# A change to a kernel

A Trainium2 kernel in raw Bass. Each change is traced through the code before it is run; then its result is given, and at the end why.

## The inputs

The reference program's inputs, by name, type and shape:

~~~text
L0_attn_x: float32 [4, 512, 128]
L0_attn_Wq: float32 [128, 128]
L0_attn_bq: float32 [128]
L0_attn_Wk: float32 [2, 128, 128]
L0_attn_bk: float32 [2, 128]
L0_attn_Wv: float32 [2, 128, 128]
L0_attn_bv: float32 [2, 128]
L0_attn_Wo: float32 [128, 128]
L0_attn_bo: float32 [128]
L0_attn_ln_g: float32 [128]
L0_attn_ln_b: float32 [128]
L0_ffn_gate_w: float32 [32, 128]
L0_ffn_gate_bias: float32 [32]
L0_ffn_expert_gate: float32 [32, 64, 128]
L0_ffn_expert_up: float32 [32, 64, 128]
L0_ffn_expert_down: float32 [32, 128, 64]
L0_ffn_shared_gate: float32 [128, 128]
L0_ffn_shared_up: float32 [128, 128]
L0_ffn_shared_down: float32 [128, 128]
L1_attn_W_up: float32 [128, 128]
L1_attn_W_v: float32 [128, 128]
L1_attn_W_proj: float32 [128, 128]
L1_attn_identity: float32 [128]
L1_attn_W_scan_raw: float32 [128, 128]
L1_ffn_gate_w: float32 [8, 128]
L1_ffn_gate_b: float32 [8]
L1_ffn_w1: float32 [8, 128, 512]
L1_ffn_b1: float32 [8, 512]
L1_ffn_w2: float32 [8, 512, 128]
L1_ffn_b2: float32 [8, 128]
~~~

## The kernel

This version passes the check below. Parts that the changes do not touch are left out, as marked.

~~~python
from contextlib import ExitStack
import numpy as np
import concourse.bass as bass
from concourse import mybir
F32 = mybir.dt.float32
BF16 = mybir.dt.bfloat16
F32R = mybir.dt.float32r
ALU = mybir.AluOpType
ACT = mybir.ActivationFunctionType
AX_X = mybir.AxisListType.X
P = 128
B, N = 4, 512
TB = N // P
NT = B * TB
E0, I0 = 32, 64
PAIRS = E0 * I0 // P
GROUPS, GE = 4, 8
TOP0 = 8
E1, H1 = 8, 512
HC = H1 // P
HEADS, HD = 16, 8
LANES, LD = 4, 32
LEVELS = 9
PAD = N // 2
LN_EPS = 1e-5
RMS_EPS = 1e-8
ROUTED = 2.5
FAR = -2.0 ** 127
EXP_LN = "natural_log_exp_and_others"
SHARED = 23500
POLAR = [(8.51425808, -25.281576, 18.7673094), (4.2570752, -3.16016629, 0.586476766),
# ... lines 32 to 36 left out
POLAR_PER_BATCH = len(POLAR) // B
POLAR_AT = 5
BQ, LN_G, LN_B, IDENTITY, BK = 0, 1, 2, 3, 4
N_COLS = 6
BV, BO = 0, 2 * P
N_ROWS = 3 * P
UNITS = PAIRS + 1
RING = 3
def item(n):
    return B + n
def downs(n):
    return n // PAIRS * UNITS + 1 + n % PAIRS + 1
def after(engine, semaphore, value):
    if not isinstance(value, int) or value > 0:
        engine.wait_ge(semaphore, value)
def build(nc, x_d, cols_d, rows_d, gate0_bias_d, gate1_bias_d, attn_w_d, gate0_d, wg_d, wu_d, wd_d,
          scan_raw_d, l1_w_d, gate1_d, w1_d, b1_d, w2_d, b2_d, out_d):
    ctx = ExitStack()
    with ctx:
        def sb(name, shape, dt=F32):
            return ctx.enter_context(nc.sbuf_tensor(name, shape, dt))
        def sem(name):
            return ctx.enter_context(nc.semaphore(name))
        shared = sb("shared", [P, SHARED])
        used = {0: 0, 1: 0}
        def carve(layer, shape):
            size = int(np.prod(shape[1:]))
            v = shared[:, used[layer]:used[layer] + size]
            used[layer] += size
            assert used[layer] <= SHARED
            dims = "abcdef"[:len(shape) - 1]
            if len(dims) > 1:
                v = v.rearrange(f"p ({' '.join(dims)}) -> p {' '.join(dims)}", **dict(zip(dims, shape[1:])))
            return v
        bank = [ctx.enter_context(nc.psum_tensor(f"bank{k}", [P, 512], F32)) for k in range(8)]
        G, U, GB, AT, Y, MISC = (0, 1), (2, 3), 4, 5, 6, 7
# ... lines 73 to 78 left out
        l1_w = sb("l1_w", [P, 3, P])
# ... lines 80 to 82 left out
        b2 = sb("b2", [E1, P])
# ... lines 84 to 87 left out
        xnT = sb("xnT", [P, B * N])
        xn1 = sb("xn1", [P, TB, P])
        state_ext = sb("state_ext", [P, B, TB + 1, P])
        x_tok = state_ext[:, :, 1:]
# ... lines 92 to 169 left out
        gate1 = sb("gate1", [P, NT, E1])
        left_tok = sb("left_tok", [P, B, TB, P])
        def at(start, shape):
            used[1] = start
            return carve(1, shape)
        mix = at(768, [P, 2, TB, LANES, LANES, LD])
        mix2 = at(5120, [P, 2, TB, LANES, 2, LD])
# ... lines 177 to 183 left out
        HT = NT // 2
        ecmp = at(13716, [P, HT, E1, E1])
        lsub = carve(1, [P, HT, E1])
        lexp = carve(1, [P, HT, E1])
        erank = carve(1, [P, HT, E1])
        emask = carve(1, [P, HT, E1])
        probs1 = carve(1, [P, HT, E1])
        z_sq = at(15268, [P, 2, TB, LANES, LD + 1])
        hT = at(16804, [P, HC, N])
        gate1T = at(16804, [P, B * N])[0:E1]
        acc = at(18852, [P, NT, P])
        qvT = at(7296, [P, B, N])
        v1T = at(16804, [P, B, N])
        score = bank[6][:, 0:2 * TB * LANES * LANES].rearrange("p (a j l m) -> p a j l m", a=2, j=TB, l=LANES)
        smax = sb("smax", [P, 2, TB, LANES])
        ssum = sb("ssum", [P, 2, TB, LANES])
        z_ms = sb("z_ms", [P, 2, TB, LANES])
        z_ln = sb("z_ln", [P, 2, TB, LANES])
        z_r = sb("z_r", [P, 2, TB, LANES])
        UP = (3, 4, 5, 3)
        FREE = (3, 4, 5, 7)
        S = {}
        def s(name):
            if name not in S:
                S[name] = sem(name)
            return S[name]
        for name in (
# ... lines 211 to 217 left out
            "at_pow s_mul s_done polar_ai_done polar_a_mm polar_gx_cp polar_ab_done polar_a2_mm polar_b_done "
            "polar_x_mm polar_x_cp l1_stat l1_var l1_pow l1_norm x1T_mm x1T_cp log1_mm log1_cp lsub_done "
            "lexp_done gate1_done g1T_mm g1T_cp acc_mm uptok_mm ld_identity ld_left0 ld_left1 ld_left2 ld_left3 state_mm sumT_cp "
            "left_tok_cp sum_done prod_done last_prod score_done smax_done ssub_done sexp_done ssum_done v_mm "
            "mix_done mix2_done z_done zsq_done zms_done zln_done "
            "zr_done zn_done xtok_done ffn_up ffn_relu ffn_down ffn_gated ffn_acc qT_mm v1_mm "
            "v1_cp qv_done yp_mm gl1_done o_mul o_done route1_step acc_done  ecmp_zero "
        ).split():
            s(name)
        block = ctx.enter_context(nc.Block())
        LD_ATTN, LD_L1 = 16 * 3, 16 * 5
        IDENT_READY, CONSTS = 3, 6
        @block.sync
        def _(sp):
            xv = x_d.rearrange("b (j p) c -> p b j c", p=P)
            for b in range(B):
                sp.dma_start(x[:, b * TB:(b + 1) * TB, :], xv[:, b]).then_inc(s(f"ld_x{b}"), 16)
            sp.dma_start(gate0_w[:], gate0_d).then_inc(s("ld_gate0"), 16)
            sp.dma_start(gate0_bias[:], gate0_bias_d.partition_broadcast(P)).then_inc(s("ld_gate0"), 16)
            sp.dma_start(wg[:, 0], wg_d[:, 0]).then_inc(s("ld_first"), 16)
            sp.dma_start(wu[:, 0], wu_d[:, 0]).then_inc(s("ld_first"), 16)
            sp.dma_start(polar_x[:], scan_raw_d).then_inc(s("ld_scan"), 16)
            sp.dma_start(wg[:, 1:5], wg_d[:, 1:5]).then_inc(s("ld_next"), 16)
            sp.dma_start(wu[:, 1:5], wu_d[:, 1:5]).then_inc(s("ld_next"), 16)
            sp.dma_start(attn_w[:], attn_w_d).then_inc(s("ld_attn"), 16)
            sp.dma_start(cols[:], cols_d).then_inc(s("ld_attn"), 16)
            sp.dma_start(rows[:], rows_d[0:N_ROWS].partition_broadcast(P)).then_inc(s("ld_attn"), 16)
            sp.dma_start(wg[:, 5:], wg_d[:, 5:]).then_inc(s("ld_wg"), 16)
            sp.dma_start(wu[:, 5:], wu_d[:, 5:]).then_inc(s("ld_wu"), 16)
            sp.dma_start(wd[:], wd_d).then_inc(s("ld_wd"), 16)
            sp.dma_start(l1_w[:], l1_w_d).then_inc(s("ld_l1"), 16)
            sp.dma_start(gate1_w[:], gate1_d).then_inc(s("ld_l1"), 16)
            sp.dma_start(gate1_bias[:], gate1_bias_d.partition_broadcast(P)).then_inc(s("ld_l1"), 16)
            sp.dma_start(b1[:], b1_d).then_inc(s("ld_l1"), 16)
            for b in range(B):
                sp.dma_start(state_ext[:, b, 0], rows_d[3 * P:4 * P].partition_broadcast(P)).then_inc(s("ld_identity"), 16)
            sp.dma_start(b2[:], b2_d).then_inc(s("ld_l1"), 16)
            sp.dma_start(w2[:, 0], w2_d[:, 0]).then_inc(s("ld_w2_0"), 16)
            sp.wait_ge(s("w_lo_done"), 10)
            sp.dma_start(w1, w1_d.rearrange("e p (u m) h -> p e u m h", m=2)).then_inc(s("ld_w1"), 16)
            def shift(k):
                b, d = k % B, 1 << k // B
                sp.wait_ge(s("xtok_done"), k + 1)
                if d == 1:
                    sp.dma_start(left_tok[d:P - 15, b], state_ext[0:P - 16, b, 1:TB + 1]).then_inc(s(f"ld_left{b}"), 16)
                    sp.dma_start(left_tok[P - 15:P, b], state_ext[P - 16:P - 1, b, 1:TB + 1]).then_inc(s(f"ld_left{b}"), 16)
                elif d < P:
                    sp.dma_start(left_tok[d:P, b], state_ext[0:P - d, b, 1:TB + 1]).then_inc(s(f"ld_left{b}"), 16)
                if d < P:
                    sp.dma_start(left_tok[0:d, b], state_ext[P - d:P, b, 0:TB]).then_inc(s(f"ld_left{b}"), 16)
                else:
                    j = d // P
                    sp.dma_start(left_tok[:, b, 0:j], state_ext[:, b, 0:1].broadcast_to([P, j, P])).then_inc(s(f"ld_left{b}"), 16)
                    sp.dma_start(left_tok[:, b, j:TB], state_ext[:, b, 1:TB + 1 - j]).then_inc(s(f"ld_left{b}"), 16)
            sp.wait_ge(s("ld_identity"), 16 * B)
            for k in range(LEVELS * B):
                shift(k)
                e, blk = divmod(k, B)
                if blk == 3 and e < E1 - 1:
                    after(sp, s("ffn_down"), e * B)
                    sp.dma_start(w2[:, (e + 1) % 2], w2_d[:, e + 1]).then_inc(s(f"ld_w2_{(e + 1) % 2}"), 16)
            ov = out_d.rearrange("b (j p) c -> p b j c", p=P)
            for b in range(B):
                sp.wait_ge(s("o_done"), b + 1)
                sp.dma_start(ov[:, b], x[:, b * TB:(b + 1) * TB, :]).then_inc(s("st_out"), 16)
            sp.wait_ge(s("st_out"), 16 * B)
        @block.gpsimd
        def _(pool):
# ... lines 286 to 313 left out
            def split_weights(m, w, units, n):
                g.tensor_copy(wgu_hi[:, m, units], w[:, units]).then_inc(s("w_hi_done"), 1)
                pool.wait_ge(s("w_hi_done"), n + 1)
                g.tensor_tensor(wgu_lo[:, m, units], w[:, units], wgu_hi[:, m, units], ALU.subtract).then_inc(s("w_lo_done"), 1)
            def token_rest(b):
                pool.wait_ge(s("xnT_hi_cp"), b + 1)
                part = slice(b * N, (b + 1) * N)
                g.tensor_tensor(xnT_lo[:, part], xnT[:, part], xnT_hi[:, part], ALU.subtract).then_inc(s("xnT_lo_done"), 1)
# ... lines 322 to 404 left out
                g.tensor_tensor(sum_tok[:, b % 2], left_tok[:, b], x_tok[:, b], ALU.add).then_inc(s("sum_done"), 1)
# ... lines 406 to 423 left out
            def scale_z(k, b):
                pool.wait_ge(s("zr_done"), k + 1)
                pool.wait_ge(s("xtok_done"), B + k)
                g.tensor_tensor(zn[:].rearrange("p j (l d) -> p j l d", l=LANES),
                                z[:, b % 2].rearrange("p j (l d) -> p j l d", l=LANES),
                                z_r[:, b % 2].unsqueeze(3).broadcast_to([P, TB, LANES, LD]), ALU.mult).then_inc(s("zn_done"), 1)
            def new_state(k, b):
                pool.wait_ge(s("zn_done"), k + 1)
                g.tensor_tensor(x_tok[:, b], zn[:], left_tok[:, b], ALU.add).then_inc(s("xtok_done"), 1)
            def slot(k, b, this=True, before=True, before2=True, ahead=True):
                if before:
                    halve_mix(k - 1, (b - 1) % B)
                    add_lanes(k - 1, (b - 1) % B)
                if before2:
                    scale_z(k - 2, (b - 2) % B)
                    new_state(k - 2, (b - 2) % B)
                if ahead:
                    sum_inputs(k + 1, (b + 1) % B)
                    last_product(k + 1, (b + 1) % B)
            def level(lev):
                for j in range(B):
                    slot(lev * B + (j + 1), (j + 1) % B)
# ... lines 446 to 454 left out
            for lev in range(1, LEVELS - 1):
                level(lev)
            top = LEVELS - 1
            slot(top * B + 1, 1)
            slot(top * B + 2, 2)
            slot(top * B + 3, 3, ahead=False)
            slot(top * B + 4, 0, this=False, ahead=False)
            slot(top * B + 5, 1, this=False, before=False, ahead=False)
        @block.tensor
        def _(pe):
            def mm(out, lhsT, rhs, start=True, stop=True):
                return nc.tensor.matmul(out, lhsT, rhs, start=start, stop=stop)
            def tr(out, in_, idm=None):
                return nc.tensor.transpose(out, in_, ident[:] if idm is None else idm)
            pe.wait_ge(s("const"), IDENT_READY)
# ... lines 470 to 542 left out
            def down(n):
                pe.wait_ge(s("h0_done"), n + 1)
                p = n % PAIRS
                mm(bank[Y][:], wd[:, 1 + p], h0[:, n % RING], False, p == PAIRS - 1).then_inc(s("dn_mm"), 1)
# ... lines 547 to 564 left out
            def turn_state(b):
                pe.wait_ge(s("state_done"), b + 1)
                tr(bank[AT][:, 0:P], state_o[:, 0:P]).then_inc(s("stT_mm"), 1)
            def state_output(b):
                pe.wait_ge(s("stT_cp"), b + 1)
                mm(bank[AT][:, 0:P], stateT[:], wo_c[:]).then_inc(s("so_mm"), 1)
# ... lines 571 to 624 left out
            def extras(b, p):
                if p == 0 and b > 0:
                    key_values(b)
                elif p == 2:
                    states(b)
                elif p == 3 and b > 0:
                    silu_y_tokens(b - 1)
                elif p == 5:
                    turn_state(b)
                elif p == 6:
                    state_output(b)
                elif p == 8:
                    attend(b, 0)
                elif p == 9:
                    attend(b, 1)
                elif p == 10 and b == B - 1:
                    router_logits(0)
                elif p == 14 and b > 0:
                    pe.wait_ge(s("polar_x_cp"), POLAR_PER_BATCH * (b + 1))
                    tokens_to_channels(b - 1, MISC)
                elif p == 15 and b > 0:
                    pe.wait_ge(s("ld_l1"), LD_L1)
                    scan_input(b - 1, MISC)
                if p == 15 and b < B - 1:
                    gates_to_rows(b + 1)
                polar_products(b, p)
# ... lines 651 to 666 left out
                    gate_rows(n)
                    if p == 2:
                        down_shared(b)
                    if n >= 2:
                        down(n - 2)
                    extras(b, p)
            def gated_biases():
                pe.wait_ge(s("ffn_acc"), (E1 - 1) * B)
                for b in range(B):
                    for j in range(TB):
                        last = tr(bank[FREE[b]][0:E1, j * P:(j + 1) * P], gate1[:, b * TB + j])
                    last.then_inc(s("g1T_mm"), 1)
                for b in range(B):
                    pe.wait_ge(s("g1T_cp"), b + 1)
                    for j in range(TB):
                        t = b * TB + j
                        last = mm(bank[FREE[b]][:, j * P:(j + 1) * P], gate1T[:, t * P:(t + 1) * P], b2[:])
                    last.then_inc(s("acc_mm"), 1)
            def sum_channels(k, b):
                pe.wait_ge(s("sum_done"), k + 1)
                if k == 0:
                    pe.wait_ge(s("silu_done"), item(B * PAIRS))
                after(pe, s("sumT_cp"), k)
                for j in range(TB):
                    last = tr(bank[0][:, j * P:(j + 1) * P], sum_tok[:, b % 2, j])
                last.then_inc(s("state_mm"), 1)
            def values(k, b):
                pe.wait_ge(s("sumT_cp"), k + 1)
                if k == 0:
                    pe.wait_ge(s("gu_done"), item(B * PAIRS))
                    pe.wait_ge(s("polar_x_cp"), len(POLAR))
                after(pe, s("mix_done"), k)
                for j in range(TB):
                    last = mm(bank[2][:, j * P:(j + 1) * P], sumT[:, b % 2, j * P:(j + 1) * P], polar_x[:])
                last.then_inc(s("v_mm"), 1)
            def expert_up(e, blk, c):
                if c == 0:
                    pe.wait_ge(s("x1lo_done"), blk + 1)
                    pe.wait_ge(s("w1_lo_done"), e + 1)
                if (e, blk, c) == (0, 0, 0):
                    pe.wait_ge(s("h0_done"), B * PAIRS)
                    pe.wait_ge(s("gate1_done"), 1)
                if c == HC - 1:
                    pe.wait_ge(s("ffn_relu"), (e * B + blk) * HC + 1)
                u, m = 2 * e + c // 2, c % 2
                tokens = slice(blk * N, (blk + 1) * N)
                mm(bank[UP[c]][:], wgu_hi[:, m, u], xnT_lo[:, tokens], True, False)
                mm(bank[UP[c]][:], wgu_hi[:, m, u], xnT_hi[:, tokens], False, False)
                mm(bank[UP[c]][:], wgu_lo[:, m, u], xnT_hi[:, tokens], False, True).then_inc(s("ffn_up"), 1)
            def expert_down(e, blk, tiles):
                n = e * B + blk
                if 0 in tiles:
                    pe.wait_ge(s("ffn_relu"), (n + 1) * HC)
                    if blk == 0:
                        pe.wait_ge(s(f"ld_w2_{e % 2}"), e // 2 * 16 + 16)
                    after(pe, s("ffn_gated"), n * TB)
                    after(pe, s("ffn_acc"), n - B)
                    if n == 0:
                        pe.wait_ge(s("route1_step"), 7 + 2)
                for j in tiles:
                    for c in range(HC):
                        last = mm(bank[7][:, j * P:(j + 1) * P], hT[:, c, j * P:(j + 1) * P],
                                  w2[:, e % 2, c], c == 0, c == HC - 1)
                if TB - 1 in tiles:
                    last.then_inc(s("ffn_down"), 1)
            def slot(k, b, this=True, ahead=True, up=None, down=None, then=None):
                if this:
                    values(k, b)
                if down:
                    expert_down(*down, range(TB))
                if then:
                    then()
                if up:
                    expert_up(*up, 0)
                    expert_up(*up, 1)
                if ahead:
                    sum_channels(k + 1, (b + 1) % B)
                if up:
                    expert_up(*up, 2)
                    expert_up(*up, 3)
            down(B * PAIRS - 2)
            sum_channels(0, 0)
            down(B * PAIRS - 1)
            silu_y_tokens(B - 1)
            values(0, 0)
            sum_channels(1, 1)
            tokens_to_channels(B - 1, MISC)
# ... lines 754 to 757 left out
            expert_up(0, 0, 1)
            sum_channels(2, 2)
            expert_up(0, 0, 2)
            expert_up(0, 0, 3)
            for k in range(2, E1 * B + 2):
                n = k - 2
                slot(k, k % B, up=divmod(n + 1, B) if n + 1 < E1 * B else None, down=divmod(n, B))
            slot(LEVELS * B - 2, B - 2, then=gated_biases)
            slot(LEVELS * B - 1, B - 1, ahead=False)
            pe.wait_ge(s("ffn_acc"), (E1 - 1) * B)
            pe.wait_ge(s("acc_done"), B)
            for b in range(B):
                mm(bank[FREE[b]][:], l1_w[:, 1], xnT[:, b * N:(b + 1) * N]).then_inc(s("v1_mm"), 1)
            pe.wait_ge(s("mix_done"), LEVELS * B)
            pe.wait_ge(s("prod_done"), LEVELS * B)
            def final_state(b):
                pe.wait_ge(s("xtok_done"), LEVELS * B + b + 1)
                for j in range(TB):
                    last = tr(bank[b][:, j * P:(j + 1) * P], x_tok[:, b, j])
                last.then_inc(s("qT_mm"), 1)
            def project(b):
                pe.wait_ge(s("qv_done"), b + 1)
                for j in range(TB):
                    last = mm(bank[b][:, j * P:(j + 1) * P], qvT[:, b, j * P:(j + 1) * P], l1_w[:, 2])
                last.then_inc(s("yp_mm"), 1)
            final_state(0)
            for b in range(1, B):
# ... lines 785 to 788 left out
        def _(act):
# ... lines 790 to 799 left out
            def channels_out0(b):
                act.wait_ge(s("xnT_mm"), b + 1)
                k = (GB, MISC)[b % 2]
                a.copy(xnT[:, b * N:(b + 1) * N], bank[k][:]).then_inc(s("xnT_cp"), 1)
                a.copy(xnT_hi[:, b * N:(b + 1) * N], bank[k][:]).then_inc(s("xnT_hi_cp"), 1)
            def token_sums_out(b):
                act.wait_ge(s("gram_mm"), b + 1)
                a.copy(gram[:, b], bank[(Y, AT)[b % 2]][:, 0:P + 1]).then_inc(s("gram_cp"), 1)
# ... lines 808 to 825 left out
            def silu_gate(i):
                act.wait_ge(s("g_mm"), i + 1)
                after(act, s("gu_done"), i - 1)
                a.activation(silu_g[:, i % 2], bank[G[i % 2]][:], ACT.Silu).then_inc(s("silu_done"), 1)
# ... lines 830 to 842 left out
            def turned_state_out(b):
                act.wait_ge(s("stT_mm"), b + 1)
                a.copy(stateT[:], bank[AT][:, 0:P]).then_inc(s("stT_cp"), 1)
            def state_output_out(b):
                act.wait_ge(s("so_mm"), b + 1)
                a.copy(state_o[:, P:2 * P], bank[AT][:, 0:P]).then_inc(s("so_cp"), 1)
# ... lines 849 to 861 left out
            def scan_input_out(b, k):
                act.wait_ge(s("uptok_mm"), b + 1)
                a.copy(x_tok[:, b].rearrange("p j c -> p (j c)"), bank[k][:]).then_inc(s("xtok_done"), 1)
            def extras(b, p):
                if p == 2 and b > 0:
                    silu_y(b - 1)
                elif p == 5:
                    turned_state_out(b)
                elif p == 6:
                    state_output_out(b)
                elif p == 8:
                    attended_out(b, 0)
                elif p == 9:
                    attended_out(b, 1)
                elif p == 12:
                    a.preload_act_table_set(EXP_LN)
                    if b > 0:
                        norm_roots("l1_var", "l1_pow", b - 1, 2)
                    attention_roots(b)
                    if b == B - 1:
                        router_exp(0)
                elif p == 14 and b > 0:
                    channels_out(b - 1, MISC)
                elif p == 15 and b > 0:
                    scan_input_out(b - 1, MISC)
                if p == 15 and b < B - 1:
                    gates_out0(b + 1)
            def router_exp(half):
                act.wait_ge(s("lsub_done"), half + 1)
                a.activation(lexp[:], lsub[:], ACT.Exp).then_inc(s("lexp_done"), 1)
            def gates_out0(b):
                act.wait_ge(s("g0T_mm"), b + 1)
                a.copy(gate0T[:, b * N:(b + 1) * N], bank[MISC if b == 0 else AT][:].bitcast(BF16)[0:3 * E0, 0:N]).then_inc(s("g0T_cp"), 1)
            silu_gate(2)
            silu_gate(3)
# ... lines 897 to 899 left out
            for b in range(B):
                for p in range(PAIRS):
                    n = b * PAIRS + p
                    if n >= 2:
                        silu_gate(item(n))
                    extras(b, p)
            def gates_out():
                for b in range(B):
                    act.wait_ge(s("g1T_mm"), b + 1)
                    a.copy(gate1T[:, b * N:(b + 1) * N], bank[FREE[b]][0:E1, :]).then_inc(s("g1T_cp"), 1)
            def sum_in(k, b):
                act.wait_ge(s("state_mm"), k + 1)
                a.copy(sumT[:, b % 2], bank[0][:]).then_inc(s("sumT_cp"), 1)
            def left_out(k, b):
                act.wait_ge(s(f"ld_left{b}"), 32 * (k // B + 1) + 16)
                after(act, s("prod_done"), k)
                a.copy(bank[1][:], left_tok[:, b].rearrange("p j c -> p (j c)")).then_inc(s("left_tok_cp"), 1)
            def expo(k, b):
                act.wait_ge(s("ssub_done"), k + 1)
                a.activation(sexp[:, b % 2], ssub[:, b % 2], ACT.Exp, scale=float(LD) ** -0.5).then_inc(s("sexp_done"), 1)
            def square(k, b):
                act.wait_ge(s("ssum_done"), k + 1)
                a.activation(z_sq[:, b % 2, :, :, LD], ssum[:, b % 2], ACT.Square, scale=(LD * RMS_EPS) ** 0.5).then_inc(s("zsq_done"), 1)
                act.wait_ge(s("z_done"), k + 1)
                a.activation(z_sq[:, b % 2, :, :, 0:LD], z[:, b % 2].rearrange("p j (l d) -> p j l d", l=LANES),
                             ACT.Square).then_inc(s("zsq_done"), 1)
            def rsqrt(k, b):
                act.wait_ge(s("zms_done"), k + 1)
                for lane in range(LANES):
                    a.activation(z_ln[:, b % 2, :, lane], z_ms[:, b % 2, :, lane], ACT.Ln,
                                 scale=float((1 + lane) ** 2) / LD).then_inc(s("zln_done"), 1)
                act.wait_ge(s("zln_done"), LANES * (k + 1))
                a.activation(z_r[:, b % 2], z_ln[:, b % 2], ACT.Exp, scale=-0.5).then_inc(s("zr_done"), 1)
            def relu(e, blk, c):
                act.wait_ge(s("ffn_up"), (e * B + blk) * HC + c + 1)
                after(act, s("ffn_down"), e * B + blk)
                a.activation(hT[:, c], bank[UP[c]][:], ACT.Relu, bias=b1[:, e, c:c + 1]).then_inc(s("ffn_relu"), 1)
            def gated(e, blk):
                n = e * B + blk
                act.wait_ge(s("gate1_done"), blk // 2 + 1)
                act.wait_ge(s("ffn_down"), n + 1)
                for j in range(TB):
                    t, y = blk * TB + j, bank[7][:, j * P:(j + 1) * P]
                    a.activation(acc[:, t] if e == 0 else y, y, ACT.Copy, scale=gate1[:, t, e:e + 1]).then_inc(s("ffn_gated"), 1)
            def slot(k, b, this=True, before=True, ahead=True, up=None, down=None, then=None):
                if ahead:
                    left_out(k + 1, (b + 1) % B)
                if this:
                    expo(k, b)
                if before:
                    square(k - 1, (b - 1) % B)
                if then:
                    then()
                if down:
                    gated(*down)
                if up:
                    relu(*up, 0)
                    relu(*up, 1)
                if before:
                    rsqrt(k - 1, (b - 1) % B)
                if ahead:
                    sum_in(k + 1, (b + 1) % B)
                if up:
                    relu(*up, 2)
                    relu(*up, 3)
            act.wait_ge(s("silu_done"), item(B * PAIRS))
            left_out(0, 0)
            sum_in(0, 0)
            silu_y(B - 1)
            a.preload_act_table_set(EXP_LN)
            left_out(1, 1)
            expo(0, 0)
# ... lines 972 to 981 left out
            relu(0, 0, 1)
            sum_in(2, 2)
            relu(0, 0, 2)
            relu(0, 0, 3)
            for k in range(2, E1 * B + 2):
                n = k - 2
                slot(k, k % B, up=divmod(n + 1, B) if n + 1 < E1 * B else None, down=divmod(n, B))
            slot(LEVELS * B - 2, B - 2, then=gates_out)
            slot(LEVELS * B - 1, B - 1, ahead=False)
            top = LEVELS - 1
            for b in range(B):
                act.wait_ge(s("v1_mm"), b + 1)
                a.copy(v1T[:, b], bank[FREE[b]][:]).then_inc(s("v1_cp"), 1)
            slot(top * B + 4, 0, this=False, ahead=False)
            for b in range(B):
                act.wait_ge(s("acc_done"), b + 1)
                a.activation(acc[:, b * TB:(b + 1) * TB], acc[:, b * TB:(b + 1) * TB], ACT.Silu).then_inc(s("gl1_done"), 1)
        @block.vector
        def _(dve):
            v = nc.vector
            tt, ts, stt = v.tensor_tensor, v.tensor_scalar, v.scalar_tensor_tensor
            def layer_norm(b, stat, var):
                layer_norm_stats(b, stat)
                layer_norm_moments(b, stat, var)
# ... lines 1006 to 1010 left out
            def layer_norm_moments(b, stat, var):
# ... lines 1012 to 1016 left out
                dve.wait_ge(s(stat), 2 * b + 2)
                ts(ln_var[:, t0:t0 + TB], ln_mv[:, t0:t0 + TB, 1], LN_EPS, None, ALU.add).then_inc(s(var), 1)
            def normalise(b, out_tile, pow_, norm):
                t0 = b * TB
# ... lines 1021 to 1035 left out
            STEPS = 20
# ... lines 1037 to 1192 left out
            def extras(b, p):
                if p == 0:
                    key_values_out(b)
                elif p == 2:
                    states_out(b)
                elif p == 4 and b > 0:
                    gate_tokens(b - 1)
                elif p == 6 and b > 0:
                    dve.wait_ge(s("x1_done"), b)
                    layer_norm_stats(b - 1, "l1_stat")
                elif p == 7 and b > 0:
                    layer_norm_moments(b - 1, "l1_stat", "l1_var")
                elif p == 10:
                    attention_stats(b)
                elif p == 11:
                    attention_moments(b)
                if b == B - 1:
                    if p == 11:
                        route1_logits(0)
                    elif p == 12:
                        route1_compare(0, range(0, E1 // 2))
                    elif p == 13:
                        route1_compare(0, range(E1 // 2, E1))
                    elif p == 14:
                        route1_ranks(0)
                    elif p == 15:
                        route1_gates(0)
                else:
                    if p == 1:
                        route_groups(b + 1)
                    elif p == 3:
                        route_tops(b + 1)
                    elif p == 5:
                        route_masks(b + 1)
                    elif p == 8:
                        route_ranks(b + 1)
                    elif p == 9:
                        route_best(b + 1)
                    elif p == 12:
                        route_weights(b + 1)
                    elif p == 13:
                        route_gates(b + 1)
                    elif p == 14:
                        route_parts(b + 1)
                polar_step(b, p)
# ... lines 1238 to 1243 left out
                v.tensor_reduce(lmax[:], logits1[:], AX_X, ALU.max).then_inc(s("route1_step"), 1)
# ... lines 1245 to 1262 left out
                v.tensor_reduce(erank[:], ecmp[:], AX_X, ALU.add).then_inc(s("route1_step"), 1)
                dve.wait_ge(s("lexp_done"), half + 1)
                v.tensor_reduce(lsum[:], lexp[:], AX_X, ALU.add).then_inc(s("route1_step"), 1)
                dve.wait_ge(s("route1_step"), n + 3)
                ts(emask[:], erank[:], 2.0, None, ALU.is_lt).then_inc(s("route1_step"), 1)
            def route1_gates(half):
                tiles, n = slice(half * HT, (half + 1) * HT), 7 * half
                dve.wait_ge(s("route1_step"), n + 4)
                v.reciprocal(lrec[:], lsum[:]).then_inc(s("route1_step"), 1)
                dve.wait_ge(s("route1_step"), n + 6)
                tt(probs1[:], lexp[:], lrec[:].unsqueeze(2).broadcast_to([P, HT, E1]), ALU.mult).then_inc(s("route1_step"), 1)
                dve.wait_ge(s("route1_step"), n + 7)
                tt(gate1[:, tiles], probs1[:], emask[:], ALU.mult).then_inc(s("gate1_done"), 1)
# ... lines 1276 to 1286 left out
            def products(k, b):
                dve.wait_ge(s("left_tok_cp"), k + 1)
                left = bank[1][:].rearrange("p (j l d) -> p j l d", j=TB, l=LANES).unsqueeze(3)
                right = x_tok[:, b].rearrange("p j (m d) -> p j m d", m=LANES)[:, :, 0:LANES - 1].unsqueeze(2)
                tt(prod[b % 2][:, :, :, 0:LANES - 1], left.broadcast_to([P, TB, LANES, LANES - 1, LD]),
                   right.broadcast_to([P, TB, LANES, LANES - 1, LD]), ALU.mult).then_inc(s("prod_done"), 1)
            def scores(k, b):
                dve.wait_ge(s("prod_done"), k + 1)
                dve.wait_ge(s("last_prod"), k + 1)
                v.tensor_reduce(score[:, b % 2], prod[b % 2][:], AX_X, ALU.add).then_inc(s("score_done"), 1)
            def score_max(k, b):
                dve.wait_ge(s("score_done"), k + 1)
                v.tensor_reduce(smax[:, b % 2], score[:, b % 2], AX_X, ALU.max).then_inc(s("smax_done"), 1)
            def softmax_shift(k, b):
                dve.wait_ge(s("smax_done"), k + 1)
                tt(ssub[:, b % 2], score[:, b % 2], smax[:, b % 2].unsqueeze(3).broadcast_to([P, TB, LANES, LANES]),
                   ALU.subtract).then_inc(s("ssub_done"), 1)
            def square_sum(k, b):
                dve.wait_ge(s("zsq_done"), 2 * k + 2)
                v.tensor_reduce(z_ms[:, b % 2], z_sq[:, b % 2], AX_X, ALU.add).then_inc(s("zms_done"), 1)
            def exp_sum(k, b):
                dve.wait_ge(s("sexp_done"), k + 1)
                v.tensor_reduce(ssum[:, b % 2], sexp[:, b % 2], AX_X, ALU.add).then_inc(s("ssum_done"), 1)
            def mix_values(k, b):
                dve.wait_ge(s("v_mm"), k + 1)
                dve.wait_ge(s("sexp_done"), k + 1)
                values = bank[2][:].rearrange("p (j m d) -> p j m d", j=TB, m=LANES).unsqueeze(2)
                tt(mix[:, b % 2], sexp[:, b % 2].unsqueeze(4).broadcast_to([P, TB, LANES, LANES, LD]),
                   values.broadcast_to([P, TB, LANES, LANES, LD]), ALU.mult).then_inc(s("mix_done"), 1)
            def expert_sum(e, blk):
                n = e * B + blk
                if e > 0:
                    dve.wait_ge(s("ffn_gated"), TB * (n + 1))
                    part = acc[:, blk * TB:(blk + 1) * TB].rearrange("p j c -> p (j c)")
                    tt(part, part, bank[7][:], ALU.add).then_inc(s("ffn_acc"), 1)
            def slot(k, b, this=True, before=True, summed=None):
                prev = (k - 1, (b - 1) % B)
                if this:
                    products(k, b)
                if summed:
                    expert_sum(*summed)
                if this:
                    scores(k, b)
                    score_max(k, b)
                    softmax_shift(k, b)
                if this:
                    exp_sum(k, b)
                    mix_values(k, b)
                if before:
                    square_sum(*prev)
            def last_batch_out():
                dve.wait_ge(s("x1T_mm"), B - 1)
                normalise(B - 1, lambda j: xn1[:, j], "l1_pow", "l1_norm")
# ... lines 1340 to 1351 left out
            route1_compare(1, range(E1))
            slot(2, 2)
            route1_ranks(1)
            route1_gates(1)
            for k in range(3, E1 * B + 2):
                slot(k, k % B, summed=divmod(k - 3, B))
            for k in range(2, B):
                slot((LEVELS - 1) * B + k, k, summed=(E1 - 1, B - 1) if k == 2 else None)
                if k == B - 1:
                    dve.wait_ge(s("ffn_acc"), (E1 - 1) * B)
                    for b in range(B):
                        dve.wait_ge(s("acc_mm"), b + 1)
                        ab = acc[:, b * TB:(b + 1) * TB].rearrange("p j c -> p (j c)")
                        tt(ab, ab, bank[FREE[b]][:], ALU.add).then_inc(s("acc_done"), 1)
            def gate_state(b):
                dve.wait_ge(s("v1_cp"), b + 1)
                dve.wait_ge(s("qT_mm"), b + 1)
                tt(qvT[:, b], v1T[:, b], bank[b][:], ALU.mult).then_inc(s("qv_done"), 1)
            gate_state(0)
            gate_state(1)
            slot(LEVELS * B, 0, this=False)
            def output(b):
                dve.wait_ge(s("yp_mm"), b + 1)
                dve.wait_ge(s("gl1_done"), b + 1)
                gb = acc[:, b * TB:(b + 1) * TB].rearrange("p j c -> p (j c)")
                tt(gb, bank[b][:], gb, ALU.mult).then_inc(s("o_mul"), 1)
                dve.wait_ge(s("o_mul"), b + 1)
                xb = x[:, b * TB:(b + 1) * TB].rearrange("p j c -> p (j c)")
                tt(xb, xb, gb, ALU.add).then_inc(s("o_done"), 1)
            gate_state(2)
            output(0)
            gate_state(3)
            for b in range(1, B):
                output(b)
_OUT_SHAPE = (B, N, P)
def kernel(**inputs):
    import numpy as np
    import concourse.bacc as bacc
    from concourse.bass_utils import run_bass_kernel_spmd as run
    w = {k: np.asarray(v) for k, v in inputs.items()}
    swap = lambda m: np.swapaxes(m, -1, -2)
    def experts_in(shared, experts):
        rows = np.concatenate([shared, experts.reshape(E0 * I0, P)]).reshape(PAIRS + 1, P, P)
        return rows.transpose(2, 0, 1)
    down = np.concatenate([swap(w["L0_ffn_shared_down"])[None],
                           swap(w["L0_ffn_expert_down"]).reshape(PAIRS, P, P)])
    arrays = {
        "x": w["L0_attn_x"],
        "cols": np.stack([w["L0_attn_bq"], w["L0_attn_ln_g"], w["L0_attn_ln_b"], w["L1_attn_identity"], *w["L0_attn_bk"]], 1),
        "rows": np.concatenate([w["L0_attn_bv"].reshape(-1), w["L0_attn_bo"], w["L1_attn_identity"]]),
        "gate0_bias": w["L0_ffn_gate_bias"],
        "gate1_bias": w["L1_ffn_gate_b"],
        "attn_w": np.stack([w["L0_attn_Wq"], *w["L0_attn_Wk"], *w["L0_attn_Wv"], w["L0_attn_Wo"]], 1),
        "gate0": swap(w["L0_ffn_gate_w"]),
        "wg": experts_in(w["L0_ffn_shared_gate"], w["L0_ffn_expert_gate"]),
        "wu": experts_in(w["L0_ffn_shared_up"], w["L0_ffn_expert_up"]),
        "wd": down.transpose(1, 0, 2),
        "scan_raw": w["L1_attn_W_scan_raw"],
        "l1_w": np.stack([swap(w["L1_attn_W_up"]), swap(w["L1_attn_W_v"]), swap(w["L1_attn_W_proj"])], 1),
        "gate1": swap(w["L1_ffn_gate_w"]),
        "w1": w["L1_ffn_w1"].reshape(E1, P, HC, P),
        "b1": w["L1_ffn_b1"].reshape(E1, HC, P).transpose(2, 0, 1),
        "w2": w["L1_ffn_w2"].reshape(E1, HC, P, P).transpose(2, 0, 1, 3),
        "b2": w["L1_ffn_b2"],
    }
    nc = bacc.Bacc("TRN2", target_bir_lowering=False, num_devices=1)
    feed, args = {}, []
    for name, value in arrays.items():
        value = np.ascontiguousarray(value)
        feed[f"in_{name}"] = value
        args.append(nc.dram_tensor(f"in_{name}", value.shape, mybir.dt.from_np(value.dtype), kind="ExternalInput").ap())
    args.append(nc.dram_tensor("out", _OUT_SHAPE, F32, kind="ExternalOutput").ap())
    build(nc, *args)
    return run(nc, [feed], core_ids=[0]).results[0]["out"]
~~~

## The check

Each version is built for the chip and then run in the instruction-level simulator with its race detector on. The run must end, and the outputs must be finite and agree with the reference within bounds. A version can fail by a data race, a semaphore race, a deadlock, NaN or inf, wrong values, a read of memory that it has not written, or a refusal by the build. The simulator fills memory that was never written with NaN and refuses most reads of bytes that still belong to an earlier tile. The race detector takes semaphore waits and drains, with what follows from them, as order. Queue order serves between TensorE's matmuls and transposes, except in the row-tile case below; on another engine it does not order a compute instruction's write after an earlier compute instruction's read, whatever the distance. It also counts as data races, when nothing orders them, two engines on one PSUM bank and 32-partition quadrant, reads included; two matmuls from different row tiles of one tiling mode into one bank and quadrant; and two Pool instructions in which different Q7 cores both read or both write the same 16 partitions, the cores being counted from each operand's start partition. A wait on an engine's compute instruction covers its earlier compute instructions. Most reads of SBUF or PSUM bytes last written under another tensor's name are refused, padding included.

## Change 1, to the kernel above

~~~diff
--- before.py
+++ after.py
@@ -190,7 +190,7 @@
         probs1 = carve(1, [P, HT, E1])
         z_sq = at(15268, [P, 2, TB, LANES, LD + 1])
         hT = at(16804, [P, HC, N])
-        gate1T = at(16804, [P, B * N])[0:E1]
+        gate1T = at(13716, [P, N])[0:E1]
         acc = at(18852, [P, NT, P])
         qvT = at(7296, [P, B, N])
         v1T = at(16804, [P, B, N])
@@ -201,7 +201,7 @@
         z_ln = sb("z_ln", [P, 2, TB, LANES])
         z_r = sb("z_r", [P, 2, TB, LANES])
         UP = (3, 4, 5, 3)
-        FREE = (3, 4, 5, 7)
+        V1 = (3, 4, 5, 4)
         S = {}
         def s(name):
             if name not in S:
@@ -221,7 +221,7 @@
             "left_tok_cp sum_done prod_done last_prod score_done smax_done ssub_done sexp_done ssum_done v_mm "
             "mix_done mix2_done z_done zsq_done zms_done zln_done "
             "zr_done zn_done xtok_done ffn_up ffn_relu ffn_down ffn_gated ffn_acc qT_mm v1_mm "
-            "v1_cp qv_done yp_mm gl1_done o_mul o_done route1_step acc_done  ecmp_zero "
+            "v1_cp qv_done yp_mm gl1_done o_mul o_done route1_step acc_done ecmp_zero last_mix2 last_z last_zn last_state "
         ).split():
             s(name)
         block = ctx.enter_context(nc.Block())
@@ -458,8 +458,8 @@
             slot(top * B + 1, 1)
             slot(top * B + 2, 2)
             slot(top * B + 3, 3, ahead=False)
-            slot(top * B + 4, 0, this=False, ahead=False)
-            slot(top * B + 5, 1, this=False, before=False, ahead=False)
+            scale_z(top * B + 2, 2)
+            new_state(top * B + 2, 2)
         @block.tensor
         def _(pe):
             def mm(out, lhsT, rhs, start=True, stop=True):
@@ -670,23 +670,29 @@
                     if n >= 2:
                         down(n - 2)
                     extras(b, p)
-            def gated_biases():
-                pe.wait_ge(s("ffn_acc"), (E1 - 1) * B)
-                for b in range(B):
-                    for j in range(TB):
-                        last = tr(bank[FREE[b]][0:E1, j * P:(j + 1) * P], gate1[:, b * TB + j])
-                    last.then_inc(s("g1T_mm"), 1)
-                for b in range(B):
-                    pe.wait_ge(s("g1T_cp"), b + 1)
-                    for j in range(TB):
-                        t = b * TB + j
-                        last = mm(bank[FREE[b]][:, j * P:(j + 1) * P], gate1T[:, t * P:(t + 1) * P], b2[:])
-                    last.then_inc(s("acc_mm"), 1)
+            def turn_gates(k, b):
+                pe.wait_ge(s("sumT_cp"), k + 2)
+                pe.wait_ge(s("gate1_done"), 2)
+                for j in range(TB):
+                    last = tr(bank[0][0:E1, j * P:(j + 1) * P], gate1[:, b * TB + j])
+                last.then_inc(s("g1T_mm"), 1)
+            def gated_biases(b):
+                pe.wait_ge(s("g1T_cp"), b + 1)
+                for j in range(TB):
+                    last = mm(bank[0][:, j * P:(j + 1) * P], gate1T[:, j * P:(j + 1) * P], b2[:])
+                last.then_inc(s("acc_mm"), 1)
+            def second_values(b):
+                if b == 0:
+                    pe.wait_ge(s("ffn_relu"), E1 * B * HC)
+                elif b == B - 1:
+                    pe.wait_ge(s("v1_cp"), V1.index(V1[b]) + 1)
+                mm(bank[V1[b]][:], l1_w[:, 1], xnT[:, b * N:(b + 1) * N]).then_inc(s("v1_mm"), 1)
             def sum_channels(k, b):
                 pe.wait_ge(s("sum_done"), k + 1)
                 if k == 0:
                     pe.wait_ge(s("silu_done"), item(B * PAIRS))
                 after(pe, s("sumT_cp"), k)
+                after(pe, s("acc_done"), min(k - (E1 - 1) * B - 2, B))
                 for j in range(TB):
                     last = tr(bank[0][:, j * P:(j + 1) * P], sum_tok[:, b % 2, j])
                 last.then_inc(s("state_mm"), 1)
@@ -729,21 +735,25 @@
                                   w2[:, e % 2, c], c == 0, c == HC - 1)
                 if TB - 1 in tiles:
                     last.then_inc(s("ffn_down"), 1)
-            def slot(k, b, this=True, ahead=True, up=None, down=None, then=None):
-                if this:
-                    values(k, b)
+            def slot(k, b, up=None, down=None, v1=(), turn=None):
+                values(k, b)
+                if down and down[0] == E1 - 1:
+                    gated_biases(down[1])
                 if down:
                     expert_down(*down, range(TB))
-                if then:
-                    then()
                 if up:
                     expert_up(*up, 0)
                     expert_up(*up, 1)
-                if ahead:
-                    sum_channels(k + 1, (b + 1) % B)
+                for n in v1[:2]:
+                    second_values(n)
+                sum_channels(k + 1, (b + 1) % B)
                 if up:
                     expert_up(*up, 2)
                     expert_up(*up, 3)
+                for n in v1[2:]:
+                    second_values(n)
+                if turn is not None:
+                    turn_gates(k, turn)
             down(B * PAIRS - 2)
             sum_channels(0, 0)
             down(B * PAIRS - 1)
@@ -761,17 +771,18 @@
             expert_up(0, 0, 3)
             for k in range(2, E1 * B + 2):
                 n = k - 2
-                slot(k, k % B, up=divmod(n + 1, B) if n + 1 < E1 * B else None, down=divmod(n, B))
-            slot(LEVELS * B - 2, B - 2, then=gated_biases)
-            slot(LEVELS * B - 1, B - 1, ahead=False)
-            pe.wait_ge(s("ffn_acc"), (E1 - 1) * B)
-            pe.wait_ge(s("acc_done"), B)
-            for b in range(B):
-                mm(bank[FREE[b]][:], l1_w[:, 1], xnT[:, b * N:(b + 1) * N]).then_inc(s("v1_mm"), 1)
-            pe.wait_ge(s("mix_done"), LEVELS * B)
-            pe.wait_ge(s("prod_done"), LEVELS * B)
+                turn = n + 1 - (E1 - 1) * B
+                slot(k, k % B, up=divmod(n + 1, B) if n + 1 < E1 * B else None, down=divmod(n, B),
+                     v1=(0, 1, 2) if n + 1 == E1 * B else (), turn=turn if 0 <= turn < B else None)
+            slot(LEVELS * B - 2, B - 2, v1=(B - 1,))
+            values(LEVELS * B - 1, B - 1)
             def final_state(b):
-                pe.wait_ge(s("xtok_done"), LEVELS * B + b + 1)
+                if b < B - 1:
+                    pe.wait_ge(s("xtok_done"), LEVELS * B + b + 1)
+                else:
+                    pe.wait_ge(s("last_state"), 1)
+                read, count = (("sumT_cp", LEVELS * B), ("prod_done", LEVELS * B), ("mix_done", LEVELS * B), ("v1_cp", 1))[b]
+                pe.wait_ge(s(read), count)
                 for j in range(TB):
                     last = tr(bank[b][:, j * P:(j + 1) * P], x_tok[:, b, j])
                 last.then_inc(s("qT_mm"), 1)
@@ -903,10 +914,14 @@
                     if n >= 2:
                         silu_gate(item(n))
                     extras(b, p)
-            def gates_out():
-                for b in range(B):
-                    act.wait_ge(s("g1T_mm"), b + 1)
-                    a.copy(gate1T[:, b * N:(b + 1) * N], bank[FREE[b]][0:E1, :]).then_inc(s("g1T_cp"), 1)
+            def gates_out(b):
+                act.wait_ge(s("g1T_mm"), b + 1)
+                after(act, s("acc_mm"), b)
+                a.copy(gate1T, bank[0][0:E1, :]).then_inc(s("g1T_cp"), 1)
+            def second_values_out(b):
+                act.wait_ge(s("ffn_down"), E1 * B)
+                act.wait_ge(s("v1_mm"), b + 1)
+                a.copy(v1T[:, b], bank[V1[b]][:]).then_inc(s("v1_cp"), 1)
             def sum_in(k, b):
                 act.wait_ge(s("state_mm"), k + 1)
                 a.copy(sumT[:, b % 2], bank[0][:]).then_inc(s("sumT_cp"), 1)
@@ -920,7 +935,10 @@
             def square(k, b):
                 act.wait_ge(s("ssum_done"), k + 1)
                 a.activation(z_sq[:, b % 2, :, :, LD], ssum[:, b % 2], ACT.Square, scale=(LD * RMS_EPS) ** 0.5).then_inc(s("zsq_done"), 1)
-                act.wait_ge(s("z_done"), k + 1)
+                if k < LEVELS * B - 1:
+                    act.wait_ge(s("z_done"), k + 1)
+                else:
+                    act.wait_ge(s("last_z"), 1)
                 a.activation(z_sq[:, b % 2, :, :, 0:LD], z[:, b % 2].rearrange("p j (l d) -> p j l d", l=LANES),
                              ACT.Square).then_inc(s("zsq_done"), 1)
             def rsqrt(k, b):
@@ -941,27 +959,24 @@
                 for j in range(TB):
                     t, y = blk * TB + j, bank[7][:, j * P:(j + 1) * P]
                     a.activation(acc[:, t] if e == 0 else y, y, ACT.Copy, scale=gate1[:, t, e:e + 1]).then_inc(s("ffn_gated"), 1)
-            def slot(k, b, this=True, before=True, ahead=True, up=None, down=None, then=None):
-                if ahead:
-                    left_out(k + 1, (b + 1) % B)
-                if this:
-                    expo(k, b)
-                if before:
-                    square(k - 1, (b - 1) % B)
-                if then:
-                    then()
+            def slot(k, b, up=None, down=None, v1=(), turn=None):
+                left_out(k + 1, (b + 1) % B)
+                expo(k, b)
+                square(k - 1, (b - 1) % B)
                 if down:
                     gated(*down)
                 if up:
                     relu(*up, 0)
                     relu(*up, 1)
-                if before:
-                    rsqrt(k - 1, (b - 1) % B)
-                if ahead:
-                    sum_in(k + 1, (b + 1) % B)
+                rsqrt(k - 1, (b - 1) % B)
+                sum_in(k + 1, (b + 1) % B)
                 if up:
                     relu(*up, 2)
                     relu(*up, 3)
+                for n in v1:
+                    second_values_out(n)
+                if turn is not None:
+                    gates_out(turn)
             act.wait_ge(s("silu_done"), item(B * PAIRS))
             left_out(0, 0)
             sum_in(0, 0)
@@ -985,17 +1000,20 @@
             relu(0, 0, 3)
             for k in range(2, E1 * B + 2):
                 n = k - 2
-                slot(k, k % B, up=divmod(n + 1, B) if n + 1 < E1 * B else None, down=divmod(n, B))
-            slot(LEVELS * B - 2, B - 2, then=gates_out)
-            slot(LEVELS * B - 1, B - 1, ahead=False)
-            top = LEVELS - 1
+                turn = n + 1 - (E1 - 1) * B
+                slot(k, k % B, up=divmod(n + 1, B) if n + 1 < E1 * B else None, down=divmod(n, B),
+                     v1=(0, 1, 2) if n + 1 == E1 * B else (), turn=turn if 0 <= turn < B else None)
+            k = LEVELS * B - 1
+            slot(k - 1, B - 2, v1=(B - 1,))
             for b in range(B):
-                act.wait_ge(s("v1_mm"), b + 1)
-                a.copy(v1T[:, b], bank[FREE[b]][:]).then_inc(s("v1_cp"), 1)
-            slot(top * B + 4, 0, this=False, ahead=False)
-            for b in range(B):
-                act.wait_ge(s("acc_done"), b + 1)
+                act.wait_ge(s("ffn_acc"), (E1 - 2) * B + b + 1)
                 a.activation(acc[:, b * TB:(b + 1) * TB], acc[:, b * TB:(b + 1) * TB], ACT.Silu).then_inc(s("gl1_done"), 1)
+            a.preload_act_table_set(EXP_LN)
+            square(k - 1, B - 2)
+            expo(k, B - 1)
+            rsqrt(k - 1, B - 2)
+            square(k, B - 1)
+            rsqrt(k, B - 1)
         @block.vector
         def _(dve):
             v = nc.vector
@@ -1319,10 +1337,17 @@
                     dve.wait_ge(s("ffn_gated"), TB * (n + 1))
                     part = acc[:, blk * TB:(blk + 1) * TB].rearrange("p j c -> p (j c)")
                     tt(part, part, bank[7][:], ALU.add).then_inc(s("ffn_acc"), 1)
+            def bias_sum(blk):
+                dve.wait_ge(s("acc_mm"), blk + 1)
+                part = acc[:, blk * TB:(blk + 1) * TB].rearrange("p j c -> p (j c)")
+                dve.wait_ge(s("ffn_acc"), (E1 - 3) * B + blk + 1)
+                tt(part, part, bank[0][:], ALU.add).then_inc(s("acc_done"), 1)
             def slot(k, b, this=True, before=True, summed=None):
                 prev = (k - 1, (b - 1) % B)
                 if this:
                     products(k, b)
+                if 0 <= k - (E1 - 1) * B - 2 < B:
+                    bias_sum(k - (E1 - 1) * B - 2)
                 if summed:
                     expert_sum(*summed)
                 if this:
@@ -1355,21 +1380,10 @@
             route1_gates(1)
             for k in range(3, E1 * B + 2):
                 slot(k, k % B, summed=divmod(k - 3, B))
-            for k in range(2, B):
-                slot((LEVELS - 1) * B + k, k, summed=(E1 - 1, B - 1) if k == 2 else None)
-                if k == B - 1:
-                    dve.wait_ge(s("ffn_acc"), (E1 - 1) * B)
-                    for b in range(B):
-                        dve.wait_ge(s("acc_mm"), b + 1)
-                        ab = acc[:, b * TB:(b + 1) * TB].rearrange("p j c -> p (j c)")
-                        tt(ab, ab, bank[FREE[b]][:], ALU.add).then_inc(s("acc_done"), 1)
             def gate_state(b):
                 dve.wait_ge(s("v1_cp"), b + 1)
                 dve.wait_ge(s("qT_mm"), b + 1)
                 tt(qvT[:, b], v1T[:, b], bank[b][:], ALU.mult).then_inc(s("qv_done"), 1)
-            gate_state(0)
-            gate_state(1)
-            slot(LEVELS * B, 0, this=False)
             def output(b):
                 dve.wait_ge(s("yp_mm"), b + 1)
                 dve.wait_ge(s("gl1_done"), b + 1)
@@ -1378,11 +1392,42 @@
                 dve.wait_ge(s("o_mul"), b + 1)
                 xb = x[:, b * TB:(b + 1) * TB].rearrange("p j c -> p (j c)")
                 tt(xb, xb, gb, ALU.add).then_inc(s("o_done"), 1)
+            slot(LEVELS * B - 2, B - 2, summed=(E1 - 1, B - 1))
+            k, b = LEVELS * B - 1, B - 1
+            products(k, b)
+            gate_state(0)
+            scores(k, b)
+            score_max(k, b)
+            softmax_shift(k, b)
+            square_sum(k - 1, b - 1)
+            exp_sum(k, b)
+            mix_values(k, b)
+            dve.wait_ge(s("mix_done"), k + 1)
+            dve.wait_ge(s("z_done"), k - 1)
+            tt(mix2[:, b % 2].rearrange("p j l m d -> p (j l) (m d)"),
+               mix[:, b % 2, :, :, 0:2].rearrange("p j l m d -> p (j l) (m d)"),
+               mix[:, b % 2, :, :, 2:4].rearrange("p j l m d -> p (j l) (m d)"), ALU.add).then_inc(s("last_mix2"), 1)
+            dve.wait_ge(s("last_mix2"), 1)
+            dve.wait_ge(s("zn_done"), k - 1)
+            m = mix2[:, b % 2].rearrange("p j l m d -> p (j l) m d")
+            zb = z[:, b % 2].rearrange("p j (l d) -> p (j l) d", l=LANES)
+            tt(zb, m[:, :, 0], m[:, :, 1], ALU.add).then_inc(s("last_z"), 1)
+            gate_state(1)
+            output(0)
+            square_sum(k, b)
+            output(1)
             gate_state(2)
-            output(0)
+            dve.wait_ge(s("zr_done"), k + 1)
+            dve.wait_ge(s("last_z"), 1)
+            tt(zb, zb, z_r[:, b % 2].rearrange("p j l -> p (j l)").unsqueeze(2).broadcast_to([P, TB * LANES, LD]),
+               ALU.mult).then_inc(s("last_zn"), 1)
+            dve.wait_ge(s("last_zn"), 1)
+            dve.wait_ge(s("last_prod"), k + 1)
+            dve.wait_ge(s("sum_done"), k + 1)
+            tt(x_tok[:, b], z[:, b % 2], left_tok[:, b], ALU.add).then_inc(s("last_state"), 1)
+            output(2)
             gate_state(3)
-            for b in range(1, B):
-                output(b)
+            output(3)
 _OUT_SHAPE = (B, N, P)
 def kernel(**inputs):
     import numpy as np
~~~

### Trace

1. Hunks in order.
- `gate1T` moves from 16804 (2048 columns) to 13716 (512 columns, partitions 0–7). `FREE` becomes `V1 = (3, 4, 5, 4)`.
- New semaphores: `last_mix2 last_z last_zn last_state`.
- Pool: the steps for k=35 go; `scale_z`/`new_state` for k=34 remain.
- PE: `turn_gates`, `gated_biases(b)` in bank 0; `second_values` in banks 3, 4, 5, 4; `sum_channels` waits `acc_done`; `final_state` gets per-bank waits.
- ACT: `gates_out(b)`, `second_values_out`; Silu moves before the last normalisation.
- DVE: `bias_sum` in slots 30–33; k=35's tail (mix2, z, zn, x_tok) runs on DVE, interleaved with `gate_state` and `output`.

2. gate1T bytes. `ecmp` holds 8·64 = 512 columns, 13716–14228, exactly the new `gate1T`. Does ACT overwrite a live `ecmp`? `turn_gates` has `pe.wait_ge(s("gate1_done"), 2)`; the second increment follows `route1_ranks(1)`, whose result feeds it, and `gates_out` waits `g1T_mm`. `ecmp` for half 1 was in use while the scan was running, so scan buffers placed there would already have clashed. The tensor's name stays `shared`. All 512 columns of rows 0–7 are written before PE reads them.

3. Bank 0, first trip. PE slot k=29 (n=27, turn=0): `sum_channels(30)` waits `acc_done` 30-30=0, hence none. `turn_gates(29,0)` waits `sumT_cp` ≥ 31, so `sum_in(30)` has read the bank. ACT ends its slot 29 with `gates_out(0)`. PE slot 30: `gated_biases(0)` waits `g1T_cp` 1, writes four column ranges, increments `acc_mm`. DVE slot 30: `bias_sum(0)` waits `acc_mm` 1. `sum_channels(31)` then waits `acc_done` 1.
Last trip: turn 3 at k=32, biases at k=33, `sum_channels(34)` waits 4; `sum_channels(35)` waits min(5,4)=4. `gates_out(b)` rewrites `gate1T` only after `acc_mm` ≥ b. Every change of reader or writer has a wait, so no bank conflict.

4. Can those waits lock? At k=33, `expert_down(7,3)` needs `ffn_acc` 27, i.e. `expert_sum(7,2)`, in DVE slot 33 behind `bias_sum(3)`. That needs `acc_mm` 4, which PE issues before `expert_down`. It needs `g1T_cp` 4 from ACT's slot 32, fed by PE's slot 32. No cycle.

5. acc on DVE. `bias_sum(blk)` waits `ffn_acc` 20+blk+1, which is `expert_sum(6,blk)`, done in slot 27+blk: past. Is `expert_sum(7,blk)`, one slot later, ordered after `bias_sum(blk)`? No wait names `acc_done` there. But in between, `score_max` waits `score_done` k+1, an increment by a later DVE instruction, and that wait covers earlier ones. For blk 3: `bias_sum(3)` in slot 33, `scores(33)`, `score_max(33)` waits 34, then slot 34's `expert_sum(7,3)`. ACT's Silu waits 24+b+1, the count of `expert_sum(7,b)`. Ordered.

6. v1. `second_values(0)` waits `ffn_relu` 128, so banks 3, 4, 5 are read out. `second_values(3)` reuses bank 4 and waits `v1_cp` ≥ V1.index(4)+1 = 2, the copy of b=1. `v1T` overlays `hT` at 16804; `second_values_out` waits `ffn_down` 32, so PE has finished reading it. PE's slot 34 needs `v1_cp` 2 from the end of ACT's slot 33, which needs only `v1_mm`, `ffn_down` and the slot's own steps. It closes.

7. Removed PE waits. Previously `mix_done` and `prod_done` 36 stood before all `final_state`. Now bank 0 waits `sumT_cp` 36 (`sum_in(35)`), bank 1 `prod_done` 36 (`products(35)` reads it, after `left_out(35)` wrote it), bank 2 `mix_done` 36, bank 3 `v1_cp` 1. Counts: `xtok_done` is 4 + k+1, so 37, 38, 39 are k=32, 33, 34; Pool still issues k=34. b=3 uses `last_state`.

8. DVE tail, mix2 and z. `mix_done` 36 orders the `mix` read; `z_done` ≥ 34 is `add_lanes(33)`, the last user of `mix2[1]`. Does `mix_values(35)` overrun Pool's read of `mix[1]` for k=33? `v_mm` 36 follows `sumT_cp` 36, which follows `sum_done` 36, and `sum_inputs(35)` comes after `halve_mix(33)` in Pool slot 34. `zn_done` 34 covers `scale_z(33)`'s read of `z[1]` and `z_r[1]`; ACT's `square(33)` is covered by the earlier `zsq_done` 68. Shapes: (j l)=16 with strides 128 and 64; (m d)=64; the z sum is [P,16,32]. All operands start at partition 0, all in SBUF.

9. In-place scale and state. `last_zn` waits `zr_done` 36, behind `square(35)`'s read of z. `last_state` writes `x_tok[3]`; earlier readers are `products(35)` (self wait `mix_done` 36), Pool's (`last_prod` 36, `sum_done` 36), and shift DMAs: `left_out(35)` waited 32·9+16 = 304, equal to 48 + 8·32. The formula z·z_r + left matches `new_state`.

10. Normalisation on ACT. Order is square(34), expo(35), rsqrt(34), square(35), rsqrt(35). DVE `square_sum(34)` waits 70, before `exp_sum(35)`: `square(34)` needs only `z_done` 35 from Pool slot 35, itself fed by k=34. `square_sum(35)` waits 72, behind `last_z`, issued earlier. `rsqrt(35)` overwrites `z_r[1]` after `zms_done` 36, which is behind DVE's `zn_done` 34 wait. `preload_act_table_set(EXP_LN)` comes after Silu.

11. Queue order for deadlock. `gate_state(0)` sits before `scores(35)`; it needs `final_state(0)`, which needs `values(35)` and so only `mix_done` 35. `output(1)` needs at most `final_state(2)`, which needs `new_state(34)` and `rsqrt(34)`, hence `expo(35)`: all already fed. `output(2)` comes after `last_state`. The lines that interleave `final_state` and `project` are left out; either natural order, state before or after the previous projection, completes.

12. Does early `gate_state(0)` write `qvT[:,0]` (7296–7808) over live `prod[1]`? The placement of `prod` is left out, as two list entries of 2048 columns each, so this cannot be settled. If they were carved in sequence from 7168 or later, entry 1 would start at 9216 or higher, clear of it; `prod[0]` was last read by `scores(34)`, covered by `score_max(34)`. Later `gate_state` writes come after `scores(35)`.

13. Weighing: no printed line gives a fault. The riskiest new access is bank 0, shared by transposes, biases and sums; `after(pe, s("acc_done"), ...)` and `sumT_cp` k+2 close it. The residual doubt is `qvT` over unseen buffers. A pass is forecast.

Verdict before the run: it passes the check (chance of passing: 85 in 100).

### Result

The version passed the check. It also gave the right result on a Trainium2 chip.

## Why change 1 passed

A near version deadlocked:

~~~text
DeadlockException: Deadlock detected!
simulate(): machine quiescent with 15 timeline(s) still parked — deadlock:
  Core 0: PE is stuck at I-3749 (Matmult, kernel.py:468): acc_done (Sem244) is 4 and must be >= 5. Everything found on this core that adds to it has run; DVE I-7197 (TensorTensor, kernel.py:1344) is the last in program order.
  Core 0: DVE is stuck at I-7236 (TensorTensor, kernel.py:1386): qT_mm (Sem235) is 0 and must be >= 1. PE I-3764 (Matmult, kernel.py:468) would add 1, but comes 13 instructions after I-3749, where PE is stuck; 3 more instructions would add to it.
[cut]
~~~

From that version to this one:

~~~diff
--- before.py
+++ after.py
@@ -693,5 +693,5 @@
                     pe.wait_ge(s("silu_done"), item(B * PAIRS))
                 after(pe, s("sumT_cp"), k)
-                after(pe, s("acc_done"), k - (E1 - 1) * B - 2)
+                after(pe, s("acc_done"), min(k - (E1 - 1) * B - 2, B))
                 for j in range(TB):
                     last = tr(bank[0][:, j * P:(j + 1) * P], sum_tok[:, b % 2, j])
~~~

During the scan, bank 0 now serves three users: channel sums, gate transposes and bias products. The most breakable point is where `sum_channels` overwrites a bias product that DVE still has to read. `after(pe, s("acc_done"), min(k - (E1 - 1) * B - 2, B))` guards it. `bias_sum` runs in DVE slots 30 to 33, so `acc_done` ends at 4. `sum_channels(31)` to `sum_channels(34)` wait for 1 to 4. `sum_channels(35)`, called from PE's slot 34, would ask for 5 without the `min`; with it, the wait is 4, which is all there is.

The near version shows exactly that. PE is parked at I-3749 with "acc_done (Sem244) is 4 and must be >= 5", and everything that adds to it has run. DVE's wait at I-7236 for `qT_mm` follows from that: the instruction that would add 1, I-3764, comes 13 after I-3749 on PE.

The rule comes from the code and the message: a wait needs a count its increments can reach. Among the waits that order the other uses of bank 0 in the scan are `sumT_cp` k + 2 before the transposes, `g1T_cp` before the bias products, and `acc_mm` before `bias_sum`. The passing version also gave the right result on the chip.

The trace in hindsight. The forecast was right. Step 3 decided it: it ran the bank 0 counts to the end and found "`sum_channels(35)` waits min(5,4)=4", the very `min` that the near version lacks; step 13 named it.

Step 10's "`square(34)` needs only `z_done` 35" is false: it also waits for `ssum_done` 35. Step 11's "needs `values(35)` and so only `mix_done` 35" is false: `values(35)` also waits for `sumT_cp` 36, and `final_state(0)` for `xtok_done` 37. None of these adds a cycle.

Step 11 rested on the left-out interleaving of `final_state` and `project`, and step 12 on a guessed place for `prod`. The pass settles both doubts for this version: no deadlock and no race there.

To carry over. When a wait's value is computed from a loop index and its increments come from a shorter run of slots, evaluate it at the last call and compare it with the total number of increments; here 5 against 4.
